# Attention normalisation and first residual add: two half-batch passes merged into one whole-batch pass

A Trainium2 kernel in raw Bass, reviewed for correctness before it was run.

## The reference

~~~python
import numpy as np
import jax
import jax.numpy as jnp
def _softmax(x, axis=-1):
    return jax.nn.softmax(x, axis=axis)
def _gelu(x):
    return jax.nn.gelu(x, approximate=True)
def _silu(x):
    return jax.nn.silu(x)
def _sigmoid(x):
    return jax.nn.sigmoid(x)
def _layernorm(x, axis=-1, eps=1e-05):
    m = jnp.mean(x, axis=axis, keepdims=True)
    v = jnp.var(x, axis=axis, keepdims=True)
    return (x - m) / jnp.sqrt(v + eps)
def _scatter_add(tgt, idx, src, axis=0):
    return tgt.at[idx].add(src)
def _segment_sum(src, seg, n):
    return jax.ops.segment_sum(src, seg, n)
kernel_name = 'mk_adj_ffn_d1_adj_r2_c212f1'
def setup_inputs(seed: int=0):
    np.random.seed(seed)
    _w = jnp.asarray
    def _rec_inputs():
        import jax
        import jax.numpy as jnp
        _gk = jax.random.key(seed)
        x = -0.0005207 + 1.001 * jax.random.normal(jax.random.fold_in(_gk, 1), (16, 512, 128), jnp.float32)
        _a = jax.random.bernoulli(jax.random.fold_in(_gk, 2), 0.00390625, (16, 512, 512))
        _a = jnp.logical_or(_a, jnp.swapaxes(_a, -1, -2))
        _a = jnp.logical_or(_a, jnp.eye(512, dtype=bool))
        adj = _a.astype(jnp.int32)
        return (x, adj)
    x, adj = _rec_inputs()
    def _L0_gnn_setup():
        import jax, jax.numpy as jnp
        import numpy as np
        B, N, F_IN, F_OUT, H = (8, 512, 128, 128, 4)
        HD = F_OUT // H
        NEG_SLOPE = 0.2
        key = jax.random.key(seed)
        k1, k2, k3 = jax.random.split(key, 3)
        x = jax.random.normal(k1, (B, N, F_IN), dtype=jnp.float32)
        adj = jnp.ones((B, N, N), dtype=jnp.int32)
        W = jax.random.normal(k2, (F_IN, F_OUT), dtype=jnp.float32) / np.sqrt(F_IN)
        a = jax.random.normal(k3, (H, 2 * HD), dtype=jnp.float32) * np.sqrt(2.0 / (H + 2 * HD))
        return {'x': x, 'adj': adj, 'W': W, 'a': a}
    _L0_gnn_all = _L0_gnn_setup()
    _L0_gnn_in = {k: v for k, v in _L0_gnn_all.items() if k in ('W', 'a')}
    del _L0_gnn_all
    def _L0_ffn_setup():
        import jax, jax.numpy as jnp
        import numpy as np
        B, S, D, H, E, K = (8, 4096, 128, 512, 8, 2)
        key = jax.random.key(seed)
        ks = jax.random.split(key, 7)
        s_in = 1.0 / np.sqrt(D)
        s_hid = 1.0 / np.sqrt(H)
        return {'x': jax.random.normal(ks[0], (B, S, D), dtype=jnp.float32), 'Wg': jax.random.uniform(ks[1], (E, D), jnp.float32, -s_in, s_in), 'bg': jax.random.uniform(ks[2], (E,), jnp.float32, -s_in, s_in), 'W1': jax.random.uniform(ks[3], (E, H, D), jnp.float32, -s_in, s_in), 'b1': jax.random.uniform(ks[4], (E, H), jnp.float32, -s_in, s_in), 'W2': jax.random.uniform(ks[5], (E, D, H), jnp.float32, -s_hid, s_hid), 'b2': jax.random.uniform(ks[6], (E, D), jnp.float32, -s_hid, s_hid)}
    _L0_ffn_all = _L0_ffn_setup()
    _L0_ffn_in = {k: v for k, v in _L0_ffn_all.items() if k in ('Wg', 'bg', 'W1', 'b1', 'W2', 'b2')}
    del _L0_ffn_all
    return {'x': x, 'adj': adj, 'L0_gnn_W': _L0_gnn_in['W'], 'L0_gnn_a': _L0_gnn_in['a'], 'L0_ffn_Wg': _L0_ffn_in['Wg'], 'L0_ffn_bg': _L0_ffn_in['bg'], 'L0_ffn_W1': _L0_ffn_in['W1'], 'L0_ffn_b1': _L0_ffn_in['b1'], 'L0_ffn_W2': _L0_ffn_in['W2'], 'L0_ffn_b2': _L0_ffn_in['b2']}
def reference(x, adj, L0_gnn_W, L0_gnn_a, L0_ffn_Wg, L0_ffn_bg, L0_ffn_W1, L0_ffn_b1, L0_ffn_W2, L0_ffn_b2):
    import jax
    import jax.numpy as jnp
    def _L0_gnn_ref(x, adj, W, a):
        import jax, jax.numpy as jnp
        import numpy as np
        B, N, F_IN, F_OUT, H = (8, 512, 128, 128, 4)
        HD = F_OUT // H
        NEG_SLOPE = 0.2
        Bq, Nq, _ = x.shape
        h = (x @ W).reshape(Bq, Nq, H, HD).transpose(0, 2, 1, 3)
        a1, a2 = (a[:, :HD], a[:, HD:])
        s1 = jnp.einsum('bhnd,hd->bhn', h, a1)
        s2 = jnp.einsum('bhmd,hd->bhm', h, a2)
        e = jax.nn.leaky_relu(s1[:, :, :, None] + s2[:, :, None, :], NEG_SLOPE)
        e = jnp.where(adj[:, None, :, :] == 0, -jnp.inf, e)
        attention = jax.nn.softmax(e, axis=-1)
        out = jnp.einsum('bhnm,bhmd->bhnd', attention, h)
        return out.transpose(0, 2, 1, 3).reshape(Bq, Nq, H * HD)
    def _L0_ffn_ref(x, Wg, bg, W1, b1, W2, b2):
        import jax, jax.numpy as jnp
        import numpy as np
        B, S, D, H, E, K = (8, 4096, 128, 512, 8, 2)
        gate_scores = jnp.einsum('bsd,ed->bse', x, Wg) + bg
        topk_scores, topk_idx = jax.lax.top_k(gate_scores, K)
        topk_probs = jax.nn.softmax(topk_scores, axis=-1)
        combine = jnp.sum(topk_probs[..., None] * jax.nn.one_hot(topk_idx, E, dtype=x.dtype), axis=-2)
        out = jnp.zeros_like(x)
        for e in range(E):
            h = jax.nn.relu(jnp.einsum('bsd,hd->bsh', x, W1[e]) + b1[e])
            y = jnp.einsum('bsh,dh->bsd', h, W2[e]) + b2[e]
            out = out + combine[..., e:e + 1] * y
        return out
    x = x + _L0_gnn_ref(_layernorm(x, axis=-1), adj, L0_gnn_W, L0_gnn_a)
    x = x + _L0_ffn_ref(_layernorm(x, axis=-1), L0_ffn_Wg, L0_ffn_bg, L0_ffn_W1, L0_ffn_b1, L0_ffn_W2, L0_ffn_b2)
    return x
_drawn_inputs = setup_inputs
def setup_inputs(seed=0):
    import zlib
    import numpy as np
    out = dict(_drawn_inputs(seed))
    spreads = {}
    factors = {'L0_ffn_b1': 4.41, 'L0_ffn_b2': 3.514}
    for name, (base, spread) in spreads.items():
        noise = np.random.default_rng([zlib.crc32(name.encode()), seed]).standard_normal(out[name].shape)
        drawn = base * np.exp(spread * noise) if base else spread * noise
        out[name] = jnp.asarray(drawn.astype(out[name].dtype))
    for name, factor in factors.items():
        out[name] = (out[name] * factor).astype(out[name].dtype)
    return out
~~~

## The kernel before

This version passed the check below.

Parts that the change does not touch are left out, as marked.

~~~python
from contextlib import ExitStack
import concourse.bass as bass
from concourse import mybir
ALU = mybir.AluOpType
ACT = mybir.ActivationFunctionType
AX = mybir.AxisListType
F32 = mybir.dt.float32
BF16 = mybir.dt.bfloat16
FP16 = mybir.dt.float16
I32 = mybir.dt.int32
U16 = mybir.dt.uint16
U8 = mybir.dt.uint8
FP8 = mybir.dt.float8e4
P = 128
NB = 16
N = 512
D = 128
NT = N // P
H = 4
HD = D // H
E = 8
HID = 512
NC = HID // P
TOK = NB * N
TILES = TOK // P
EPS = 1e-5
SLOPE = 0.2
SHIFT = 60.0
VW = 2 * (HD + 1)
BLK = 256
BT = BLK // P
CAP = TOK + BLK
BLOCKS = 2 * TOK // BLK + E - 1
TAB = BLOCKS + 1
XS_ROWS = E * CAP + BLK
ROW = D + 2
YBUF = 8
XSCALE = 1024.0
C_ID, C_TRI, C_SEL, C_MASK, C_REV, C_BASE, C_TOK, C_IOTA, C_HALF, C_ONE = range(10)
_W = [P, P, H * P, H, E, E, TILES, TAB, NT, P]
_O = [sum(_W[:k]) for k in range(len(_W))]
NCONST = sum(_W)
# ... lines 43 to 68 left out
def ge(eng, sem, value):
    if isinstance(value, int) and value <= 0:
        return
    eng.wait_ge(sem, value)
def hold(eng, sem, value, turns):
    if isinstance(value, int) and value <= 0:
        return
    eng.wait_ge(sem, value)
    eng.sem_inc(turns, 1)
def tail(B):
    return isinstance(B.n, int) and B.n >= TAIL
class Chain:
    def __init__(self, eng, sem, per, n):
# ... lines 82 to 84 left out
        ins.then_inc(self.sem, 1)
    def now(self):
        return self.n * self.per + self.k
    def wait(self):
        self.eng.wait_ge(self.sem, self.now())
    def after(self, k):
        self.eng.wait_ge(self.sem, self.n * self.per + k)
SIGNS = H * NT
PAIRS = H // 2
EDGE = 0x8181
GROUPS = [(0, 1), (1, 1)] + [(b, 2) for b in range(2, NB, 2)]
LN1_DONE = [2 * NT * sum(n for _, n in GROUPS[:g + 1]) for g in range(len(GROUPS))]
TAIL = NB - 2
EARLY = 12
FULL = -(-(2 * N * EARLY - E * (BLK - 1)) // BLK)
SHARED = 16
SCALES = 17
PIECES = 4
LN_STEPS, S_STEPS, MX_STEPS, ARG_STEPS, X_STEPS, ATT_STEPS, ROUTE_STEPS, PLACE_STEPS = 8, 5, 2, 6, 2, 4, 13, 9
def build(nc, x, adj, W, a, Wg, bg, W1, b1, W2, b2, const, out):
    with ExitStack() as ctx:
        def sb(name, shape, dt=F32):
            return ctx.enter_context(nc.sbuf_tensor(name, shape, dt))
        def ps(name, shape, dt=F32):
            return ctx.enter_context(nc.psum_tensor(name, shape, dt))
        def sem(name):
            return ctx.enter_context(nc.semaphore(name))
        xs = nc.dram_tensor("expert_rows", [XS_ROWS, ROW], F32, kind="Internal").ap()
        ybuf = nc.dram_tensor("expert_out", [2 * TOK, D], F32, kind="Internal").ap()
        cst = sb("cst", [P, NCONST])
        def C(k, rows=P):
            return cst[0:rows, _O[k]:_O[k] + _W[k]]
        ident = C(C_ID)
        identb = sb("identb", [P, P], BF16)
        identh = sb("identh", [P, P], FP16)
        trib = sb("trib", [P, P], BF16)
        onesb = sb("onesb", [P, P], BF16)
        selb = sb("selb", [P, H * P], BF16)
        xr = sb("xr", [P, TILES, D])
        adji = sb("adji", [P, 2, NT, N], I32)
        edge = sb("edge", [P, 2, NT, N], U16)
        G = sb("G", [P, 2, H, NT, N], BF16)
# ... lines 127 to 142 left out
        V = sb("V", [P, 2, 2, NT, H, VW])
        V3 = sb("V3", [P, 2, NT, H, VW], BF16)
        T = sb("T", [P, NT, H, 2, HD + 1])
        rec = sb("rec", [P, NT, H])
        att = sb("att", [P, NT, D])
        mv2 = sb("mv2", [P, NT, 2])
        bs2 = sb("bs2", [P, NT, 6])
# ... lines 150 to 158 left out
        OH = sb("OH", [P, 2, NT, E])
# ... lines 160 to 164 left out
        PR = sb("PR", [P, 2, TILES])
# ... lines 166 to 171 left out
        WT = sb("WT", [P, D])
# ... lines 173 to 220 left out
        TR = bank[4]
        HP = bank[5]
        GS = bank[6]
        MS = bank[7]
# ... lines 225 to 254 left out
        S = {n: sem(n) for n in names.split()}
# ... lines 256 to 283 left out
        def _(sp):
            sp.dma_start(xr[:, 0:NT, :], xd[:, 0:NT, :]).then_inc(S["ld_x0"], 16)
            sp.dma_start(cst[:, :], const).then_inc(S["ld_const"], 16)
            sp.dma_start(Wr[:, :], W).then_inc(S["ld_small"], 16)
            sp.dma_start(Wgr[:, :], Wg).then_inc(S["ld_small"], 16)
            def load_adj(B):
                ge(sp, S["edge_ready"], B.n - 1)
                sp.dma_start(adji[:, B.p], adjd[bass.ds(B.n, 1)].rearrange("b p t n -> p (b t) n")) \
                  .then_inc(ld_adj[B.p], 16)
            sp.dma_start(xr[:, NT:4 * NT, :], xd[:, NT:4 * NT, :]).then_inc(S["ld_x1"], 16)
            load_adj(Batch(0))
            sp.dma_start(W1r, W1.rearrange("d e h -> d (e h)")).then_inc(S["ld_w1"], 16)
            sp.dma_start(xr[:, 4 * NT:TILES, :], xd[:, 4 * NT:TILES, :]).then_inc(S["ld_x2"], 16)
            load_adj(Batch(1))
            sp.dma_start(b1r[:, :], b1.rearrange("p e c -> p (e c)")).then_inc(S["ld_w2"], 16)
# ... lines 299 to 325 left out
            def load_y(n, q, k):
                ge(sp, stored[k], q * 16)
                sp.dma_start(yin[k], yd[:, bass.ds(n * NT, NT), :, :]).then_inc(ld_y[k], 16)
            for n in range(NB):
                load_y(n, n // YBUF, n % YBUF)
# ... lines 331 to 333 left out
        def _(pool):
            def rstd(name, mv, rs, B, ready, scale=1.0):
                hold(pool, ready, B.n * LN_STEPS + LN_STEPS, S["pool_turns"])
                c = Chain(pool, S[name], 2, B.n)
                c.did(pool.tensor_scalar(rs[:, :], mv[:, :, 1], scale ** -2, EPS * scale ** -2,
                                         ALU.mult, ALU.add))
                hold(pool, S[name], c.now(), S["pool_turns"])
                c.did(pool.tensor_tensor(rs[:, :], rs[:, :], C(C_HALF), ALU.pow))
            def rstd1(g):
                b, n = GROUPS[g]
                r = rs1[:, b * NT:(b + n) * NT]
                half = C(C_HALF).unsqueeze(1).to_broadcast([P, n, NT])
                hold(pool, S["ln1"], LN1_DONE[g], S["pool_turns"])
                pool.tensor_scalar(r, mv1[:, b * NT:(b + n) * NT, 1], 1.0, EPS, ALU.mult, ALU.add) \
                    .then_inc(S["var1_ready"], 1)
                hold(pool, S["var1_ready"], g + 1, S["pool_turns"])
                r = r.rearrange("p (a t) -> p a t", t=NT)
                pool.tensor_tensor(r, r, half, ALU.pow).then_inc(S["rstd1_ready"], 1)
            def rstd2(Q):
                hold(pool, S["xn2_ready"], Q.n * NT, S["pool_turns"])
                hold(pool, S["nb2_ready"], Q.n, S["pool_turns"])
                rstd("rstd2", mv2, rs2, Q, S["ln2"], XSCALE)
            def low_part(M):
                hold(pool, S["v_steps"], M.n * X_STEPS + X_STEPS, S["pool_turns"])
                hold(pool, S["o_ready"], (M.n - 1) * NT, S["pool_turns"])
                pool.tensor_tensor(V[:, M.p, 1].rearrange("p t h v -> p (t h v)"),
                                   V[:, M.p, 0].rearrange("p t h v -> p (t h v)"),
                                   Vhi[:, M.p, 0].rearrange("p t h v -> p (t h v)"), ALU.subtract) \
                    .then_inc(S["rest_ready"], 1)
            def scatter(Z, j):
                if j == 0:
                    hold(pool, S["place_steps"], Z.n * PLACE_STEPS + PLACE_STEPS, S["pool_turns"])
                    hold(pool, S["lo_ready"], Z.n + 1, S["pool_turns"])
                for k in range(2):
                    pool.indirect_dma_start(
                        xs, bass.IndirectOffsetOnAxis(ap=idx[:, Z.q, k, j:j + 1], axis=0),
                        rowt[:, Z.q, j, :], None).then_inc(scattered[Z.q], 16)
            def low_rows(Q):
                hold(pool, S["hi_ready"], Q.n + 1, S["pool_turns"])
                pool.tensor_tensor(rowt[:, Q.q, :, D // 2:D].bitcast(FP16), xn2[:, :, :],
                                   rowt[:, Q.q, :, 0:D // 2].bitcast(FP16), ALU.subtract) \
                    .then_inc(S["lo_ready"], 1)
            def add(R, half):
                hold(pool, S["att_steps"], R.n * ATT_STEPS + 2 * half + 2, S["pool_turns"])
                xh = xr[:, bass.ds(R.n * NT + 2 * half, 2), :]
                pool.tensor_tensor(xh, xh, att[:, 2 * half:2 * half + 2, :], ALU.add).then_inc(S["x1_ready"], 1)
            def body(at):
                p0, m1, m2, m3, m4 = at(0), at(-1), at(-2), at(-3), at(-4)
                if p0:
                    low_part(p0)
                if m4:
                    scatter(m4, 0)
                if at.s is not None and at.s + 3 < len(GROUPS):
                    rstd1(at.s + 3)
                if m3 and not tail(m3):
                    low_rows(m3)
                if m2:
                    rstd2(m2)
                if m4:
                    scatter(m4, 1)
                if m1 and not tail(m1):
                    add(m1, 0)
                if m4:
                    scatter(m4, 2)
                    scatter(m4, 3)
                if m1 and not tail(m1):
                    add(m1, 1)
            hold(pool, S["ld_const"], 16, S["pool_turns"])
            pool.dma_start(b2b[:, :, :].rearrange("p e d -> p (e d)"),
                           b2.rearrange("e d -> (e d)").partition_broadcast(P)).then_inc(S["small_ready"], 16)
            pool.dma_start(bgb[:, :], bg.partition_broadcast(P)).then_inc(S["small_ready"], 16)
            for g in range(3):
                rstd1(g)
            slots(pool, body, 0, NB + 1)
            def send(B):
                hold(pool, S["bidx_ready"], B.n + 1, S["pool_turns"])
                hold(pool, S["y_ready"], B.n + 1, S["pool_turns"])
                for t in range(BT):
                    pool.indirect_dma_start(
                        ybuf, bass.IndirectOffsetOnAxis(ap=bidx[:, B.o, t:t + 1], axis=0),
                        ysb[:, B.q, t, :], None, bounds_check=2 * TOK - 1, oob_is_err=False) \
                        .then_inc(back[B.q], 16)
            b13, b14, b15 = Batch(NB - 3), Batch(NB - 2), Batch(NB - 1)
            scatter(b13, 0)
            rstd2(b15)
# ... lines 419 to 437 left out
        def _(act):
            for k in range(2):
                for h in range(H):
                    lo = HD * (1 - k)
                    act.dma_start(acol[HD * h:HD * (h + 1), k:k + 1],
                                  a[h:h + 1, lo:lo + HD].rearrange("h d -> d h")).then_inc(S["ld_small"], 16)
            def high_weights(raw, split, scale, k):
                act.wait_ge(S["scale_steps"], SCALES)
# ... lines 446 to 457 left out
            def normalise(dst, src, rs, nb, ready, first=0):
                for j in range(NT):
                    act.activation(dst[:, j, :], src[:, j, :], ACT.Identity, bias=nb[:, bass.ds(first + j, 1)],
                                   scale=rs[:, bass.ds(first + j, 1)]).then_inc(ready, 1)
            def normalised(L):
                known = isinstance(L.n, int) and L.n < NB // 2
# ... lines 464 to 483 left out
            def exponentials(M):
                act.wait_ge(S["arg_steps"], M.n * ARG_STEPS + ARG_STEPS)
                ge(act, S["t_steps"], (M.n - 1) * NT)
                act.activation(Ex[:, M.p], arg[:, :, :, :], ACT.Exp).then_inc(S["exp_ready"], 1)
# ... lines 488 to 528 left out
            def hidden(at):
                X, U = at(3), at(2)
# ... lines 531 to 568 left out
            def first(n, q, k):
                act.wait_ge(ld_y[k], q * 16 + 16)
                for j in range(NT):
                    act.activation(yin[k][:, j, 0, :], yin[k][:, j, 0, :], ACT.Copy,
                                   scale=PR[:, 0, bass.ds(n * NT + j, 1)]).then_inc(S["first_ready"], 1)
            def store(n, k):
                act.wait_ge(S["final_ready"], n + 1)
                act.dma_start(outd[:, bass.ds(n * NT, NT), :], yin[k][:, :, 1, :]).then_inc(stored[k], 16)
            for n in range(NB):
                first(n, n // YBUF, n % YBUF)
# ... lines 579 to 582 left out
        def _(dve):
# ... lines 584 to 626 left out
            def scales():
# ... lines 628 to 636 left out
                k.wait()
                k.did(dve.reciprocal(sc[:, 12:13], sc[:, 4:5]))
                k.did(dve.reciprocal(sc[:, 13:14], sc[:, 5:6]))
                k.did(dve.reciprocal(sc[:, 14:15], sc[:, 6:7]))
                k.wait()
                k.did(dve.tensor_scalar(sc[:, 3:4], sc[:, 12:13], 2.0 ** 13, None, ALU.mult))
# ... lines 643 to 650 left out
            def low_weights(raw, split, scale, p, done):
                w = E * HID // PIECES
                dve.wait_ge(S["w_act"], done)
                dve.scalar_tensor_tensor(split[:, 1, p * w:(p + 1) * w], raw[:, p * w:(p + 1) * w], scale,
                                         split[:, 0, p * w:(p + 1) * w], ALU.mult, ALU.subtract) \
                   .then_inc(S["w_dve"], 1)
            def shift(nb, mv, rs, rstd_ready, nb_ready, used, B):
                dve.wait_ge(rstd_ready, B.n * 2 + 2)
                ge(dve, used, B.n * NT)
                dve.scalar_tensor_tensor(nb[:, :], mv[:, :, 0], -1.0, rs[:, :], ALU.mult, ALU.mult).then_inc(nb_ready, 1)
            def edges(M):
                dve.wait_ge(ld_adj[M.p], M.h * 16 + 16)
                ge(dve, S["o_ready"], (M.n - 1) * NT)
                dve.tensor_scalar(edge[:, M.p], adji[:, M.p], 0.0, float(EDGE), ALU.not_equal, ALU.mult) \
                   .then_inc(S["edge_ready"], 1)
            def mask(M, g):
                dve.wait_ge(S["z_used"], M.n * SIGNS + (g + 1) * 2 * NT)
                dve.wait_ge(S["edge_ready"], M.n + 1)
                w = Gw[:, M.p, g].rearrange("p t n -> p (t n)")
                dve.tensor_tensor(w, w, edge[:, M.p].rearrange("p t n -> p (t n)"), ALU.bitwise_and) \
                   .then_inc(S["g_ready"], 1)
            def scaled_sums(R, nt):
                dve.wait_ge(S["o_ready"], R.n * NT + nt + 1)
                if nt == 0:
                    dve.wait_ge(S["exp_ready"], R.n + 1)
                f = Ex[:, R.p, 2:4, nt, :].rearrange("p q h -> p h q").unsqueeze(3).to_broadcast([P, H, 2, HD + 1])
                dve.tensor_tensor(T[:, nt], Ob[nt % 2][:, 0:H * VW].rearrange("p (h q v) -> p h q v", q=2, v=HD + 1),
                                  f, ALU.mult).then_inc(S["t_steps"], 1)
            def residual(R, half):
                ts = slice(2 * half, 2 * half + 2)
                dve.wait_ge(S["t_steps"], R.n * NT + 2 * half + 2)
                dve.tensor_tensor(T[:, ts, :, 0, :], T[:, ts, :, 0, :], T[:, ts, :, 1, :], ALU.subtract) \
                   .then_inc(S["sum_ready"], 1)
            def attention(R, half):
                c = Chain(dve, S["att_steps"], ATT_STEPS, R.n)
                c.k = 2 * half
                ts = slice(2 * half, 2 * half + 2)
                dve.wait_ge(S["sum_ready"], R.n * 2 + half + 1)
                ge(dve, S["x1_ready"], R.n * 2 + half - 1)
                c.did(dve.reciprocal(rec[:, ts, :], T[:, ts, :, 0, HD]))
                c.wait()
                c.did(dve.tensor_tensor(
                    att[:, ts, :].rearrange("p t (h d) -> p t h d", d=HD), T[:, ts, :, 0, 0:HD],
                    rec[:, ts, :].unsqueeze(3).to_broadcast([P, 2, H, HD]), ALU.mult))
                if tail(R):
                    c.wait()
                    xh = xr[:, R.n * NT + 2 * half:R.n * NT + 2 * half + 2, :]
                    dve.tensor_tensor(xh, xh, att[:, ts, :], ALU.add).then_inc(S["x1_ready"], 1)
            def low_rows(Q):
                dve.wait_ge(S["hi_ready"], Q.n + 1)
                dve.tensor_tensor(rowt[:, Q.q, :, D // 2:D].bitcast(FP16), xn2[:, :, :],
                                  rowt[:, Q.q, :, 0:D // 2].bitcast(FP16), ALU.subtract).then_inc(S["lo_ready"], 1)
            def stats2(R, half):
                c = Chain(dve, S["ln2"], LN_STEPS, R.n)
                c.k = 4 * half
                hold(dve, S["x1_ready"], R.n * 2 + half + 1, S["dve_turns"])
                if half == 0:
                    hold(dve, S["nb2_ready"], R.n, S["dve_turns"])
                stats(c, xr[:, bass.ds(R.n * NT, NT), :], bs2, mv2, [2 * half, 2 * half + 1])
            def shift1(g):
                b, n = GROUPS[g]
                t = slice(b * NT, (b + n) * NT)
                dve.wait_ge(S["rstd1_ready"], g + 1)
                dve.scalar_tensor_tensor(nb1[:, t], mv1[:, t, 0], -1.0, rs1[:, t], ALU.mult, ALU.mult) \
                   .then_inc(S["nb1_ready"], 1)
            def shift2(Q):
                shift(nb2, mv2, rs2, S["rstd2"], S["nb2_ready"], S["xn2_ready"], Q)
            def scores(F):
                st = Chain(dve, S["s_steps"], S_STEPS, F.n)
                dve.wait_ge(S["h_ready"], F.n + 1)
                ge(dve, S["sT_ready"], F.n)
                st.did(dve.tensor_copy(s3[:, :, 0, :], s12p))
                ge(dve, S["z_used"], (F.n - 1) * SIGNS)
                st.did(dve.tensor_copy(s2c[:, F.p], s12p[:, :, 0:H]))
                st.after(1)
                st.did(dve.tensor_tensor(s3[:, :, 1, :], s3[:, :, 0, :], s3hi[:, :, 0, :], ALU.subtract))
                st.wait()
                st.did(dve.tensor_tensor(s3[:, :, 2, :], s3[:, :, 1, :], s3hi[:, :, 1, :], ALU.subtract))
                st.did(dve.tensor_reduce(mxp[:, :], s3[:, :, 0, 0:H].rearrange("p t h -> p h t"), AX.X, ALU.max))
            def largest(F):
                mc = Chain(dve, S["mx_steps"], MX_STEPS, F.n)
                dve.wait_ge(S["rows_ready"], F.n + 1)
                mc.did(dve.tensor_reduce(mx[:, :], mxT, AX.X, ALU.max))
            def diagonal(F):
                mc = Chain(dve, S["mx_steps"], MX_STEPS, F.n)
                mc.k = 1
                mc.wait()
                ge(dve, S["S_ready"], F.n)
                mc.did(dve.tensor_scalar(diag[:, :], C(C_ID, H)[:, 0:H], mx[:, 0:1], None, ALU.mult))
            def arguments(M):
                ac = Chain(dve, S["arg_steps"], ARG_STEPS, M.n)
                dve.wait_ge(S["S_ready"], M.n + 1)
                ge(dve, S["exp_ready"], M.n)
                Sb = Sp.unsqueeze(1).to_broadcast([P, NT, H])
                s2, s1 = s3[:, :, 0, 0:H], s3[:, :, 0, H:2 * H]
                ac.did(dve.scalar_tensor_tensor(arg[:, 0], s2, SHIFT, Sb, ALU.add, ALU.subtract))
                ac.did(dve.tensor_tensor(zt[:, :, :], s1, Sb, ALU.add))
                ac.wait()
# ... lines 749 to 798 left out
            def difference(Q):
                dve.wait_ge(S["route_steps"], Q.n * ROUTE_STEPS + 8)
                ge(dve, S["ed_ready"], Q.n)
                dve.tensor_tensor(dm[:, :], m01[:, 1, :], m01[:, 0, :], ALU.subtract).then_inc(S["dm_ready"], 1)
            def positions(Z):
                pc = Chain(dve, S["place_steps"], PLACE_STEPS, Z.n)
# ... lines 805 to 835 left out
            def counts(row):
                dve.wait_ge(S["place_steps"], (EARLY if row == 0 else NB) * PLACE_STEPS)
                did(dve.tensor_tensor(cnt[:, row, :], carry[:, :], C(C_BASE), ALU.subtract))
            def whole(row, src, extra):
# ... lines 840 to 847 left out
            def passed(lo, hi, ends):
                c = cube[:, lo:hi, :]
                did(dve.tensor_tensor(c, C(C_IOTA)[:, lo:hi].unsqueeze(2).to_broadcast([P, hi - lo, E]),
                                      cnt[:, ends, :].unsqueeze(1).to_broadcast([P, hi - lo, E]), ALU.is_ge))
                did(dve.tensor_reduce(tf[:, 0, lo:hi], c, AX.X, ALU.add))
            def starts(lo, hi, jump, first):
                c = cube[:, lo:hi, :]
                did(dve.tensor_tensor(c, c, cnt[:, jump, :].unsqueeze(1).to_broadcast([P, hi - lo, E]), ALU.mult))
                did(dve.tensor_reduce(tf[:, 1, lo:hi], c, AX.X, ALU.add))
                r = tf[:, 1, lo:hi]
                if first is not None:
                    did(dve.tensor_scalar(tf[:, 2, lo:hi], r, cnt[:, first, 0:1], None, ALU.add))
                    r = tf[:, 2, lo:hi]
# ... lines 861 to 871 left out
            def done_blocks():
                did(dve.tensor_tensor(cnt[:, 6, :], cnt[:, 4, :], cnt[:, 1, :], ALU.subtract))
                did(dve.tensor_scalar(cnt[:, 7, :], cnt[:, 6, :], -1.0, float(FULL), ALU.mult, ALU.add))
                did(dve.scalar_tensor_tensor(cnt[:, 8, :], cnt[:, 7, :], 0.0, cnt[:, 1, :], ALU.max, ALU.min))
            def table2a():
                whole(10, 9, BLK - 1)
                did(dve.tensor_tensor(cnt[:, 11, :], cnt[:, 10, :], cnt[:, 8, :], ALU.subtract))
                prefix(11)
                did(dve.tensor_scalar(cnt[:, 15, :], cnt[:, 14, :], float(FULL), None, ALU.add))
            def table2b():
                did(dve.tensor_tensor(cnt[:, 16, 0:E - 1], cnt[:, 8, 1:E], cnt[:, 10, 0:E - 1], ALU.subtract))
                did(dve.tensor_scalar(cnt[:, 16, E - 1:E], cnt[:, 10, E - 1:E], -1.0, None, ALU.mult))
                did(dve.tensor_scalar(cnt[:, 17, :], cnt[:, 16, :], float(BLK), float(CAP), ALU.mult, ALU.add))
                did(dve.tensor_scalar(cnt[:, 18, :], cnt[:, 8, :], float(BLK), -float(BLK * FULL), ALU.mult, ALU.add))
                passed(FULL, TAB, 15)
            def table2c():
                starts(FULL, TAB, 17, 18)
            def body(at):
                p1, p0, m1, m2, m3, m4 = at(1), at(0), at(-1), at(-2), at(-3), at(-4)
                if at.s == 0:
                    dve.wait_ge(S["small_ready"], 32)
                if at.s == 3:
                    scales()
                if m2:
                    residual(m2, 0)
                if m4:
                    route(m4, 8)
                if m3:
                    shift2(m3)
                if m2:
                    attention(m2, 0)
                if m4:
                    route(m4, 9)
                if at.s == -1:
                    group_stats(1)
                    shift1(0)
                    group_stats(2)
                    dve.wait_ge(S["ld_w1"], 16)
                    largest_weights(W1r, 0)
                if at.s == 0:
                    shift1(1)
                    shift1(2)
                if at.s is not None and 0 < at.s <= len(GROUPS) - 3:
                    shift1(at.s + 2)
                if p0:
                    largest(p0)
                if m4:
                    difference(m4)
                    route(m4, 10)
                if m2:
                    scaled_sums(m2, 2)
                if p0:
                    diagonal(p0)
                if m4:
                    route(m4, 11)
                if m1:
                    mask(m1, 1)
                if m2:
                    scaled_sums(m2, 3)
                if m4:
                    route(m4, 12)
                if m2:
                    residual(m2, 1)
                if p0:
                    arguments(p0)
                if m4:
                    positions(m4)
                if m2:
                    attention(m2, 1)
                if m4:
                    chosen(m4)
                if p0:
                    values(p0)
                if m4:
                    places(m4)
                if at.s == 2:
                    top_rows()
                if m1:
                    scaled_sums(m1, 0)
                if at.s is not None and 0 <= at.s and at.s + 3 < len(GROUPS):
                    group_stats(at.s + 3)
                if m2:
                    stats2(m2, 0)
                if m3:
                    route(m3, 0)
                if m3:
                    route(m3, 1)
                if p0:
                    edges(p0)
                if m3:
                    route(m3, 2)
                if p0:
                    third_part(p0)
                if m3:
                    route(m3, 3)
                    if tail(m3):
                        low_rows(m3)
                if m2:
                    stats2(m2, 1)
                if m3:
                    route(m3, 4)
                if p1:
                    scores(p1)
                if m3:
                    route(m3, 5)
                if m1:
                    scaled_sums(m1, 1)
                if m3:
                    route(m3, 6)
                if p0:
                    mask(p0, 0)
                if m3:
                    route(m3, 7)
                if at.s == 1:
                    dve.wait_ge(S["ld_w2"], 32)
                    largest_weights(b1r[:, :], 2)
                    largest_weights(W2r, 1)
# ... lines 989 to 998 left out
            def split(U):
# ... lines 1000 to 1003 left out
                c.wait()
                c.did(dve.tensor_tensor(hp[:, U.q, 1], h32[:, U.p], hp[:, U.q, 0], ALU.subtract))
            def work(at):
                U, Y = at(2), at(0)
                if U:
                    dve.wait_ge(ld_rows[U.q], U.f * 16 + 16)
                    ge(dve, back[U.q], (U.f - 1) * 16 * BT)
                    dve.scalar_tensor_tensor(bidx[:, U.o, :], xb[:, U.q, :, D + 1], tf[:, 5, bass.ds(U.n, 1)],
                                             xb[:, U.q, :, D], ALU.not_equal, ALU.add).then_inc(S["bidx_ready"], 1)
                    split(U)
                if Y:
                    ex = dve.value_load(tab[0:1, 1, bass.ds(Y.n, 1)], min_val=0, max_val=E - 1)
                    dve.wait_ge(S["down_ready"], Y.n + 1)
                    ge(dve, back[Y.q], Y.f * 16 * BT)
                    dve.scalar_tensor_tensor(ysb[:, Y.q], Yp(Y), sc[:, 11:12],
                                             b2b[:, bass.ds(ex, 1), :].to_broadcast([P, BT, D]),
                                             ALU.mult, ALU.add).then_inc(S["y_ready"], 1)
            b13, b14, b15 = Batch(NB - 3), Batch(NB - 2), Batch(NB - 1)
            residual(b15, 0)
            route(b13, 8)
            shift2(b14)
            attention(b15, 0)
            route(b13, 9)
            difference(b13)
            route(b13, 10)
            scaled_sums(b15, 2)
            route(b13, 11)
            scaled_sums(b15, 3)
            route(b13, 12)
            residual(b15, 1)
            positions(b13)
            attention(b15, 1)
            chosen(b13)
            places(b13)
            stats2(b15, 0)
            stats2(b15, 1)
            low_rows(b14)
            for k in range(8):
                route(b14, k)
            shift2(b15)
            work(step(-2))
            for k in range(8, ROUTE_STEPS):
                route(b14, k)
            difference(b14)
            work(step(-1))
            positions(b14)
            chosen(b14)
            places(b14)
            work(step(0))
            for k in range(4):
# ... lines 1054 to 1057 left out
            work(step(1))
            for k in range(8, ROUTE_STEPS):
                route(b15, k)
            difference(b15)
# ... lines 1062 to 1076 left out
            def second(n, q, k):
                dve.wait_ge(ld_y[k], q * 16 + 16)
                for j in range(NT):
                    dve.scalar_tensor_tensor(yin[k][:, j, 1, :], yin[k][:, j, 1, :], PR[:, 1, bass.ds(n * NT + j, 1)],
                                             xr[:, bass.ds(n * NT + j, 1), :].rearrange("p a d -> p (a d)"),
                                             ALU.mult, ALU.add).then_inc(S["second_ready"], 1)
# ... lines 1083 to 1089 left out
        def _(pe):
# ... lines 1091 to 1160 left out
            def transpose_s(F):
                pe.wait_ge(S["s_steps"], F.n * S_STEPS + S_STEPS)
                ge(pe, S["rows_ready"], F.n)
                for j in range(NT):
# ... lines 1165 to 1167 left out
            def maximum(F):
                pe.wait_ge(S["mx_steps"], F.n * MX_STEPS + MX_STEPS)
                mm(Sp, C(C_ONE, H), diag[:, :], start=True, stop=True).then_inc(S["S_ready"], 1)
            def ranks(Z):
                pe.wait_ge(S["route_steps"], Z.n * ROUTE_STEPS + ROUTE_STEPS)
                mm(rkp, trib[:, :], sel[:, :, :], start=True, stop=False, skip_group_check=True)
                for j in range(NT - 1):
# ... lines 1175 to 1180 left out
            def body(at):
# ... lines 1182 to 1191 left out
                if m4:
                    ge(pe, S["route_steps"], (m4.n - 1) * ROUTE_STEPS + 1)
                    if m5:
                        pe.wait_ge(S["place_steps"], m5.n * PLACE_STEPS + 3)
                    if m4.n == 0:
                        pe.wait_ge(S["scale_steps"], 3)
# ... lines 1198 to 1212 left out
                if p0:
                    ge(pe, S["s_steps"], (p0.n - 1) * S_STEPS + 2)
                    if m1:
                        pe.wait_ge(S["mx_steps"], m1.n * MX_STEPS + 1)
                    if m1:
                        pe.wait_ge(S["arg_steps"], m1.n * ARG_STEPS + 2)
                    products(p0)
                if m2:
# ... lines 1221 to 1227 left out
                if p0:
                    ge(pe, S["mx_steps"], (p0.n - 1) * MX_STEPS + 1)
                    pe.wait_ge(S["s_steps"], p0.n * S_STEPS + 2)
                    if m1:
                        pe.wait_ge(S["arg_steps"], m1.n * ARG_STEPS + 2)
                    transpose_s(p0)
                if m2:
# ... lines 1235 to 1245 left out
                if p0:
                    ge(pe, S["arg_steps"], (p0.n - 1) * ARG_STEPS + 2)
                    pe.wait_ge(S["s_steps"], p0.n * S_STEPS + 2)
                    pe.wait_ge(S["mx_steps"], p0.n * MX_STEPS + 1)
                    maximum(p0)
                if m1:
                    sums(m1, 0, 1)
                if m4:
                    ge(pe, S["place_steps"], (m4.n - 1) * PLACE_STEPS + 3)
                    pe.wait_ge(S["route_steps"], m4.n * ROUTE_STEPS + 1)
                    ranks(m4)
                if p0:
# ... lines 1258 to 1267 left out
            def layers(at):
                X, U, Y = at(3), at(2), at(0)
                if X:
                    pe.wait_ge(ld_rows[X.q], X.f * 16 + 16)
                    ge(pe, S["xt_ready"], X.n if X.n < SHARED else X.n - 1)
                    if X.n == 0:
                        pe.wait_ge(S["v_steps"], NB * X_STEPS)
                    if X.n == SHARED:
                        pe.wait_ge(S["xn2T_ready"], NB)
# ... lines 1277 to 1282 left out
                if U:
                    if U.n == 0:
                        pe.wait_ge(S["w_dve"], 2 * PIECES)
                        pe.wait_ge(S["z_used"], NB * SIGNS)
                        pe.wait_ge(S["t_steps"], NB * NT)
                    pe.wait_ge(S["xt_ready"], U.n + 1)
                    ge(pe, S["hid_ready"], (U.n - 1) * NC)
# ... lines 1290 to 1298 left out
                if Y:
                    if Y.n == 0:
                        pe.wait_ge(S["arg_steps"], NB * ARG_STEPS)
                        pe.wait_ge(S["rows_ready"], NB)
                    if Y.n == SHARED:
                        pe.wait_ge(S["place_steps"], NB * PLACE_STEPS)
                    pe.wait_ge(S["split_steps"], Y.n * 2 + 2)
                    ge(pe, S["y_ready"], Y.n if Y.n < SHARED else Y.n - 1)
# ... lines 1307 to 1315 left out
            def gate_after(Q):
                pe.wait_ge(S["route_steps"], (Q.n - 1) * ROUTE_STEPS + 1)
                pe.wait_ge(S["place_steps"], (Q.n - 1) * PLACE_STEPS + 3)
                gate(Q)
            def ranks_after(Z):
                pe.wait_ge(S["place_steps"], (Z.n - 1) * PLACE_STEPS + 3)
                pe.wait_ge(S["route_steps"], Z.n * ROUTE_STEPS + 1)
                ranks(Z)
            pe.wait_ge(S["xn2T_ready"], b14.n)
# ... lines 1325 to 1340 left out
_INS = ["x", "adj", "L0_gnn_W", "L0_gnn_a", "L0_ffn_Wg", "L0_ffn_bg", "L0_ffn_W1", "L0_ffn_b1", "L0_ffn_W2", "L0_ffn_b2"]
def kernel(**inputs):
# ... lines 1343 to 1347 left out
    for name in _INS:
# ... lines 1349 to 1359 left out
        args.append(nc.dram_tensor(f"in_{name}", arr.shape, mybir.dt.from_np(arr.dtype), kind="ExternalInput").ap())
    arrays["in_const"] = constants(np)
    args.append(nc.dram_tensor("in_const", (P, NCONST), F32, kind="ExternalInput").ap())
    args.append(nc.dram_tensor("out_0", (NB, N, D), F32, kind="ExternalOutput").ap())
# ... lines 1364 to 1367 left out
~~~

## The change

The attention epilogue used to run twice per batch, over two node tiles at a time: subtract the two scaled sums, take the reciprocal, multiply, then add to the residual stream. This version runs each step once over all four tiles, which halves the number of small Vector and Pool instructions and their waits. `ATT_STEPS` drops to 2, and `sum_ready` and `x1_ready` now count one per batch. `T` is now read late in the slot, so `scaled_sums` gains a wait on `att_steps` before the next batch overwrites it.

~~~diff
--- before.py
+++ after.py
@@ -99,9 +99,9 @@
 FULL = -(-(2 * N * EARLY - E * (BLK - 1)) // BLK)
 SHARED = 16
 SCALES = 17
 PIECES = 4
-LN_STEPS, S_STEPS, MX_STEPS, ARG_STEPS, X_STEPS, ATT_STEPS, ROUTE_STEPS, PLACE_STEPS = 8, 5, 2, 6, 2, 4, 13, 9
+LN_STEPS, S_STEPS, MX_STEPS, ARG_STEPS, X_STEPS, ATT_STEPS, ROUTE_STEPS, PLACE_STEPS = 8, 5, 2, 6, 2, 2, 13, 9
 def build(nc, x, adj, W, a, Wg, bg, W1, b1, W2, b2, const, out):
     with ExitStack() as ctx:
         def sb(name, shape, dt=F32):
             return ctx.enter_context(nc.sbuf_tensor(name, shape, dt))
@@ -372,12 +372,12 @@
                 hold(pool, S["hi_ready"], Q.n + 1, S["pool_turns"])
                 pool.tensor_tensor(rowt[:, Q.q, :, D // 2:D].bitcast(FP16), xn2[:, :, :],
                                    rowt[:, Q.q, :, 0:D // 2].bitcast(FP16), ALU.subtract) \
                     .then_inc(S["lo_ready"], 1)
-            def add(R, half):
-                hold(pool, S["att_steps"], R.n * ATT_STEPS + 2 * half + 2, S["pool_turns"])
-                xh = xr[:, bass.ds(R.n * NT + 2 * half, 2), :]
-                pool.tensor_tensor(xh, xh, att[:, 2 * half:2 * half + 2, :], ALU.add).then_inc(S["x1_ready"], 1)
+            def add(R):
+                hold(pool, S["att_steps"], R.n * ATT_STEPS + ATT_STEPS, S["pool_turns"])
+                xh = xr[:, R.n * NT:(R.n + 1) * NT, :]
+                pool.tensor_tensor(xh, xh, att[:, :, :], ALU.add).then_inc(S["x1_ready"], 1)
             def body(at):
                 p0, m1, m2, m3, m4 = at(0), at(-1), at(-2), at(-3), at(-4)
                 if p0:
                     low_part(p0)
@@ -390,15 +390,13 @@
                 if m2:
                     rstd2(m2)
                 if m4:
                     scatter(m4, 1)
-                if m1 and not tail(m1):
-                    add(m1, 0)
                 if m4:
                     scatter(m4, 2)
                     scatter(m4, 3)
                 if m1 and not tail(m1):
-                    add(m1, 1)
+                    add(m1)
             hold(pool, S["ld_const"], 16, S["pool_turns"])
             pool.dma_start(b2b[:, :, :].rearrange("p e d -> p (e d)"),
                            b2.rearrange("e d -> (e d)").partition_broadcast(P)).then_inc(S["small_ready"], 16)
             pool.dma_start(bgb[:, :], bg.partition_broadcast(P)).then_inc(S["small_ready"], 16)
@@ -672,39 +670,37 @@
             def scaled_sums(R, nt):
                 dve.wait_ge(S["o_ready"], R.n * NT + nt + 1)
                 if nt == 0:
                     dve.wait_ge(S["exp_ready"], R.n + 1)
+                    ge(dve, S["att_steps"], R.n * ATT_STEPS)
                 f = Ex[:, R.p, 2:4, nt, :].rearrange("p q h -> p h q").unsqueeze(3).to_broadcast([P, H, 2, HD + 1])
                 dve.tensor_tensor(T[:, nt], Ob[nt % 2][:, 0:H * VW].rearrange("p (h q v) -> p h q v", q=2, v=HD + 1),
                                   f, ALU.mult).then_inc(S["t_steps"], 1)
-            def residual(R, half):
-                ts = slice(2 * half, 2 * half + 2)
-                dve.wait_ge(S["t_steps"], R.n * NT + 2 * half + 2)
-                dve.tensor_tensor(T[:, ts, :, 0, :], T[:, ts, :, 0, :], T[:, ts, :, 1, :], ALU.subtract) \
+            def residual(R):
+                dve.wait_ge(S["t_steps"], R.n * NT + NT)
+                dve.tensor_tensor(T[:, :, :, 0, :], T[:, :, :, 0, :], T[:, :, :, 1, :], ALU.subtract) \
                    .then_inc(S["sum_ready"], 1)
-            def attention(R, half):
+            def attention(R):
                 c = Chain(dve, S["att_steps"], ATT_STEPS, R.n)
-                c.k = 2 * half
-                ts = slice(2 * half, 2 * half + 2)
-                dve.wait_ge(S["sum_ready"], R.n * 2 + half + 1)
-                ge(dve, S["x1_ready"], R.n * 2 + half - 1)
-                c.did(dve.reciprocal(rec[:, ts, :], T[:, ts, :, 0, HD]))
+                dve.wait_ge(S["sum_ready"], R.n + 1)
+                ge(dve, S["x1_ready"], R.n)
+                c.did(dve.reciprocal(rec[:, :, :], T[:, :, :, 0, HD]))
                 c.wait()
                 c.did(dve.tensor_tensor(
-                    att[:, ts, :].rearrange("p t (h d) -> p t h d", d=HD), T[:, ts, :, 0, 0:HD],
-                    rec[:, ts, :].unsqueeze(3).to_broadcast([P, 2, H, HD]), ALU.mult))
+                    att[:, :, :].rearrange("p t (h d) -> p t h d", d=HD), T[:, :, :, 0, 0:HD],
+                    rec[:, :, :].unsqueeze(3).to_broadcast([P, NT, H, HD]), ALU.mult))
                 if tail(R):
                     c.wait()
-                    xh = xr[:, R.n * NT + 2 * half:R.n * NT + 2 * half + 2, :]
-                    dve.tensor_tensor(xh, xh, att[:, ts, :], ALU.add).then_inc(S["x1_ready"], 1)
+                    xh = xr[:, R.n * NT:(R.n + 1) * NT, :]
+                    dve.tensor_tensor(xh, xh, att[:, :, :], ALU.add).then_inc(S["x1_ready"], 1)
             def low_rows(Q):
                 dve.wait_ge(S["hi_ready"], Q.n + 1)
                 dve.tensor_tensor(rowt[:, Q.q, :, D // 2:D].bitcast(FP16), xn2[:, :, :],
                                   rowt[:, Q.q, :, 0:D // 2].bitcast(FP16), ALU.subtract).then_inc(S["lo_ready"], 1)
             def stats2(R, half):
                 c = Chain(dve, S["ln2"], LN_STEPS, R.n)
                 c.k = 4 * half
-                hold(dve, S["x1_ready"], R.n * 2 + half + 1, S["dve_turns"])
+                hold(dve, S["x1_ready"], R.n + 1, S["dve_turns"])
                 if half == 0:
                     hold(dve, S["nb2_ready"], R.n, S["dve_turns"])
                 stats(c, xr[:, bass.ds(R.n * NT, NT), :], bs2, mv2, [2 * half, 2 * half + 1])
             def shift1(g):
@@ -891,16 +887,12 @@
                 if at.s == 0:
                     dve.wait_ge(S["small_ready"], 32)
                 if at.s == 3:
                     scales()
-                if m2:
-                    residual(m2, 0)
                 if m4:
                     route(m4, 8)
                 if m3:
                     shift2(m3)
-                if m2:
-                    attention(m2, 0)
                 if m4:
                     route(m4, 9)
                 if at.s == -1:
                     group_stats(1)
@@ -930,15 +922,15 @@
                     scaled_sums(m2, 3)
                 if m4:
                     route(m4, 12)
                 if m2:
-                    residual(m2, 1)
+                    residual(m2)
                 if p0:
                     arguments(p0)
                 if m4:
                     positions(m4)
                 if m2:
-                    attention(m2, 1)
+                    attention(m2)
                 if m4:
                     chosen(m4)
                 if p0:
                     values(p0)
@@ -949,10 +941,8 @@
                 if m1:
                     scaled_sums(m1, 0)
                 if at.s is not None and 0 <= at.s and at.s + 3 < len(GROUPS):
                     group_stats(at.s + 3)
-                if m2:
-                    stats2(m2, 0)
                 if m3:
                     route(m3, 0)
                 if m3:
                     route(m3, 1)
@@ -966,8 +956,9 @@
                     route(m3, 3)
                     if tail(m3):
                         low_rows(m3)
                 if m2:
+                    stats2(m2, 0)
                     stats2(m2, 1)
                 if m3:
                     route(m3, 4)
                 if p1:
@@ -1018,22 +1009,20 @@
                     dve.scalar_tensor_tensor(ysb[:, Y.q], Yp(Y), sc[:, 11:12],
                                              b2b[:, bass.ds(ex, 1), :].to_broadcast([P, BT, D]),
                                              ALU.mult, ALU.add).then_inc(S["y_ready"], 1)
             b13, b14, b15 = Batch(NB - 3), Batch(NB - 2), Batch(NB - 1)
-            residual(b15, 0)
             route(b13, 8)
             shift2(b14)
-            attention(b15, 0)
             route(b13, 9)
             difference(b13)
             route(b13, 10)
             scaled_sums(b15, 2)
             route(b13, 11)
             scaled_sums(b15, 3)
             route(b13, 12)
-            residual(b15, 1)
+            residual(b15)
             positions(b13)
-            attention(b15, 1)
+            attention(b15)
             chosen(b13)
             places(b13)
             stats2(b15, 0)
             stats2(b15, 1)
~~~

## The check

The check is the build for the chip, then a run in the instruction-level simulator with its race detector on. The run must end, and the outputs must be finite and agree with the reference within bounds. The ways it can end:

A. it passes
B. a data race: two accesses to the same memory (SBUF, PSUM or DRAM) that nothing orders, a PSUM bank conflict among them
C. a semaphore race: a wait that different increments can meet, or an increment or clear that is not ordered with a wait and can change what the wait sees
D. deadlock or hang: instructions wait on each other for ever, whether the build finds the cycle, the simulator stops, or the run times out
E. NaN or inf turns up in an output or on the way
F. wrong values: finite, but they differ from the reference by more than the check allows
G. a read of memory that was never written or still holds another tile's data, or an access out of bounds
H. the build refuses the kernel: no space, an operand or instruction that the hardware rules do not allow, or a check of the builder such as low-precision accumulation
I. the chip stops the program with an error

## The review, before the run

**`T` reuse (highest risk).** `T` has one buffer, and `scaled_sums(m1, 0)` now follows `attention(m2)` closely in the same slot. The Trainium skill's "VectorE: DVE Perf Modes" says that program order alone does not make dependent Vector instructions safe.
- The new line `ge(dve, S["att_steps"], R.n * ATT_STEPS)` covers the overwrite. For R=1 it waits for 2, which is both steps of batch 0. For R=15 it waits for 30, met by `attention(b14)` in slot 16, before `scaled_sums(b15, 0)`. R=0 is skipped by `ge`.
- Tiles 1 to 3 are written later in the same queue, behind that wait.

**Within one batch.**
- `residual` waits for `t_steps >= R.n*NT + NT`. In the body it stands after `scaled_sums(m2, 3)` and before `scaled_sums(m1, 0)`. After the loop it stands after `scaled_sums(b15, 3)`.
- `attention` waits for `sum_ready >= R.n + 1`, and there is one increment per batch.
- The reciprocal takes `att_steps` to 2n+1, `c.wait()` waits for exactly that, and the multiply takes it to 2n+2. The tail's second `c.wait()` waits for 2n+2.

**`att` and `rec` reuse.** `ge(dve, S["x1_ready"], R.n)` means that every earlier add has finished. Each add itself waited for the multiply that read `rec`, so both buffers are free.

**`x1_ready` with two producers.** Pool increments it for batches 0 to 13, and Vector for 14 and 15. Before it touches batch 14, Vector waits for 14, so Pool's last increment precedes Vector's first. `stats2` waits for R.n+1 in both halves: 15 and 16 in the tail, 16 in all. The visible uses of `x1_ready`, `sum_ready` and `att_steps` are all converted, with no stale factor of two.

**Deadlock.** Take Vector slot t.
- Pool sits at `add(t-2)`, the end of its slot t-1, until `attention(t-2)`. The old `add(m1, 1)` waited at the same Vector point.
- What Vector needs from Pool earlier in slot t is `rstd2(t-3)` and the rstd1 group for `shift1`. Both stand before that add in Pool's slot t-1.
- Afterwards Pool runs `low_part(t)`, once `values(t)` is done, and this feeds `third_part(t)`. `stats2` comes later still.
- No visible wait uses only the first half of `att_steps`, `x1_ready` or `ln2` except the code being merged. `rstd2` needs all eight `ln2` steps, and the second `stats2` half already stood after these routes. No new cycle appears.
- In slots 15 and 16 Pool skips the add through `tail`, and Vector does its own.

**`bs2` and `mv2`.** `hold(dve, S["nb2_ready"], R.n, ...)` stays on half 0. `shift2(m3)` runs earlier in the slot and meets it. The two halves still use `c.k` 0 and 4 of `LN_STEPS` 8.

**`turns` semaphores.** Pool makes one `hold` fewer per non-tail batch. No visible line waits on `pool_turns` or `dve_turns`.

**Shapes.** Subtract covers [P,4,4,33], reciprocal [P,4,4], multiply [P,4,4,32] with `rec` broadcast, and add [P,4,128]. The dimension count matches the version that passed; only the tile extent grows from 2 to 4. All operands are float32 in SBUF, so Pool touches no PSUM.

**Numerics.** Each element goes through the same operations in the same order, and every slice written is read after all four tiles exist.

**Least trusted place.** In Pool's `add`, `xr[:, R.n * NT:(R.n + 1) * NT, :]` replaces a `bass.ds` slice. If `slots` emits a runtime loop, R.n is an expression there and the builder may refuse the slice. Tests such as `at.s is not None` hint at such a loop. However, the final loops are plain `range(NB)` that still use `bass.ds`, and `layers` compares `X.n < SHARED` as an integer. Both suggest that the loops are unrolled and the `bass.ds` calls are left over. With integers the slice is exact: batch 13 covers tiles 52 to 55.

Chances: A 86%, B 3%, C 1%, D 2%, E 0.5%, F 1%, G 0.5%, H 5.5%, I 0.5%.

Forecast: A

## The result

The version passed the check. It also gave the right result on a Trainium2 chip.

## An earlier try

An earlier version of this change failed with a data race:

~~~text
RaceCondition: Single-core race (core 0)
WRITE(T) without proper synchronization with prior op READ(T) which is DVE instruction #145, but this WRITE is only synchronized with DVE instructions through #144.
Prior Instruction I-7154 : DVE TensorTensor wait:S[att_steps]>=1 out=[dt.float32@att_set:[[512, 128], [1, 512]]] in=[dt.float32@T_set:[[1056, 128], [66, 16], [1, 32]], dt.float32@rec_set:[[16, 128], [1, 16], [0, 32]]] op=AluOpType.mult  update:S[att_steps]++1
Current Instruction I-7165 : DVE TensorTensor wait:S[exp_ready]>=2 out=[dt.float32@T_set:[[1056, 128], [1, 264]]] in=[dt.float32@bank2_set:[[512, 128], [1, 264]], dt.float32@Ex_set+96:[[128, 128], [1, 4], [16, 2], [0, 33]]] op=AluOpType.mult  update:S[t_steps]++1
~~~

From that version to this one:

~~~diff
--- before.py
+++ after.py
@@ -665,18 +665,19 @@
                 dve.wait_ge(S["z_used"], M.n * SIGNS + (g + 1) * 2 * NT)
                 dve.wait_ge(S["edge_ready"], M.n + 1)
                 w = Gw[:, M.p, g].rearrange("p t n -> p (t n)")
                 dve.tensor_tensor(w, w, edge[:, M.p].rearrange("p t n -> p (t n)"), ALU.bitwise_and) \
                    .then_inc(S["g_ready"], 1)
             def scaled_sums(R, nt):
                 dve.wait_ge(S["o_ready"], R.n * NT + nt + 1)
                 if nt == 0:
                     dve.wait_ge(S["exp_ready"], R.n + 1)
+                    ge(dve, S["att_steps"], R.n * ATT_STEPS)
                 f = Ex[:, R.p, 2:4, nt, :].rearrange("p q h -> p h q").unsqueeze(3).to_broadcast([P, H, 2, HD + 1])
                 dve.tensor_tensor(T[:, nt], Ob[nt % 2][:, 0:H * VW].rearrange("p (h q v) -> p h q v", q=2, v=HD + 1),
                                   f, ALU.mult).then_inc(S["t_steps"], 1)
             def residual(R):
                 dve.wait_ge(S["t_steps"], R.n * NT + NT)
                 dve.tensor_tensor(T[:, :, :, 0, :], T[:, :, :, 0, :], T[:, :, :, 1, :], ALU.subtract) \
                    .then_inc(S["sum_ready"], 1)
             def attention(R):
                 c = Chain(dve, S["att_steps"], ATT_STEPS, R.n)
~~~

## Why

**`T` overwritten by the next batch: the place the earlier try decides.** `T` has one buffer. `scaled_sums(m1, 0)` writes `T[:, 0]` in the same Vector slot in which `attention(m2)` reads from all four tiles of `T`.

The earlier try had no wait on `att_steps` there, and the simulator reported a race. The writer carries `wait:S[exp_ready]>=2`. That is `R.n + 1` with R=1, and only `nt == 0` has this wait, so it is batch 1's first scaled sum. The reader waits for `att_steps>=1` and raises `att_steps`, so it is batch 0's multiply. Its input pattern on `T`, `[66, 16], [1, 32]`, spans 16 groups, which is four tiles of four heads. The write, `[1, 264]`, is tile 0. The two overlap.

The cure is `ge(dve, S["att_steps"], R.n * ATT_STEPS)`. For R=1 it waits for 2, which only the reciprocal and the multiply of batch 0 can supply. For R=15 it waits for 30, reached after `attention(b14)`. Tiles 1 to 3 are written later in the same queue, behind this wait.

**Why the version before needed no such line.** There the late half read only tiles 2 and 3. Tile 0 had been read by `attention(m2, 0)`. The `c.wait()` in `attention(m2, 1)` required `att_steps` to reach 4n+3, and that count includes the early half's multiply. Tiles 2 and 3 were overwritten only after `attention` of the next batch's half 0, whose own `c.wait()` required 4n+1, n now being that next batch, and so covered the whole batch before it. The order came, at least in part, from waits placed for `rec`. Merging the halves put the read of tile 0 behind the `c.wait()` for `rec`, so that wait no longer stood between the read and the write.

**Reads of `T` inside one batch.** `residual` waits for `R.n * NT + NT` on `t_steps`, so all four sums exist. `attention` waits for `R.n + 1` on `sum_ready`, raised once per batch. The multiply's `c.wait()` covers the reciprocal.

**`att` and `rec`.** `ge(dve, S["x1_ready"], R.n)` holds the next batch until the add of the batch before has read `att`. That add itself waited for both `att_steps`.

**`x1_ready` from two engines.** Pool supplies batches 0 to 13 and Vector 14 and 15. Vector's `attention(b14)` first waits for 14, so the two sources do not overlap. `stats2` waits for `R.n + 1`.

**Counts.** `ATT_STEPS` had to fall to 2 together with the merge. With 4 kept (not run), `attention` of batch 0 would raise `att_steps` to 2. Later in Vector's queue, `scaled_sums` of batch 1 would wait for 4, and Pool's `add` of batch 0 would wait for 4. The only further increments stand behind Vector's wait, so both would wait for ever.

**The slot order.** Pool's `add(m1)` in its slot t-1 waits for Vector's `attention` of batch t-2 in slot t. The `rstd2` and `rstd1` results that Vector needs before that point are produced earlier in Pool's slot t-1. The run ended, which fits this.

**The slice in `add`.** `xr[:, R.n * NT:(R.n + 1) * NT, :]` replaced a `bass.ds` slice. The build accepted it and the values agreed.

**Not settled.** Only the new `att_steps` wait in `scaled_sums` has been tried both ways. Whether each other wait is needed, and whether the merge saves time, no run above shows. The helper that runs the slots is left out, so whether it unrolls its trips is not shown.

## On a chip

The version gave the right result in a run on a Trainium2 chip, so nothing the simulator fails to model spoiled that run. What the racing earlier try would do on a chip is not run: the Trainium skill's "VectorE: DVE Perf Modes" reports stale data for a read soon after a write on the same engine, and reports no measurement of a write soon after a read.

## The review in hindsight

The forecast was right. The deciding step was to put the reuse of `T` first and to count the new wait with numbers: "For R=1 it waits for 2, which is both steps of batch 0." The earlier try raced at exactly that pair, batch 0's multiply and batch 1's first scaled sum. The review also checked that the later tiles stand behind the wait and that the last batch's 30 is reached.

It did not explain why the version before was safe without such a line. That would have shown why a new wait is needed here: the `c.wait()` of the second half used to stand between the read and the write of tile 0, and after the merge it does not.

The slice in `add` was named least trusted, and H had the largest share after A. The argument there, from left-over `bass.ds` calls, was thin, and the pass settles only that the build accepted the slice and the values agreed.

## What to carry to other kernels

When two partial passes over a one-buffer tile become one, list for each part of the tile the last read and the next write, and find the wait between them anew. The old order may have come from a wait placed for another buffer, which the merge can remove or move. Vector instructions in one queue still need that wait or an explicit drain: the race detector reported two Vector instructions that stood in program order. Lower the step constant and every threshold on the semaphores concerned together with the number of increments.
